# A change to a kernel

A Trainium2 kernel in raw Bass. Each change is traced through the code before it is run; then its result is given, and at the end why.

## The inputs

From the reference program:

~~~python
kernel_name = 'mk_conv_preact_d2_conv_nchw256_r4_310a32'
~~~

The reference program's inputs, by name, type and shape:

~~~text
x: float32 [8, 64, 16, 16]
L0_conv_mask: float32 [8, 1, 32, 32]
L1_conv_weight: float32 [16, 16, 3, 3]
L1_conv_alphas: float32 [1, 16]
L1_conv_betas: float32 [1, 16]
L1_conv_bias: float32 [64]
~~~

## The kernel

This version passes the check below. Parts that the changes do not touch are left out, as marked.

~~~python
from contextlib import ExitStack
import concourse.bass as bass
from concourse import mybir
import numpy as np
N, C, H, W = 8, 64, 16, 16
HW = H * W
UNITS = 2
IPU = 2
G = 8
L = G * G
P = 128
TAPS = 9
R = 4
OC = C // R
BLOCKS = R // 2
GN_EPS = 1e-5
SCALE = 10.0
MASK_SIDE = 32
ROUND = 1.5 * 2.0 ** 23
FILL = {"x": 8, "statistics": 4, "high f of unit 0": 5, "low f of unit 0": 1, "high f of unit 1": 4,
        "low f of unit 1": 3, "sums of unit 0": 2}
F_SCALE = 16.0
Y_SCALE = 16.0
P_SCALE = 256.0
W_SCALE = 256.0
X1_SCALE = F_SCALE * P_SCALE
MIN_NORM2 = (1e-4 * F_SCALE) ** 2
SHIFTS = [(0, 0), (0, 1), (0, -1), (1, 0), (-1, 0), (1, 1), (1, -1), (-1, 1), (-1, -1)]
C_AVG, C_EYE = 0, P
# ... lines 30 to 32 left out
K_DIAG = K_FUSE2 + 3 * P
K_SHIFT = K_DIAG + L
K16_COLS = K_SHIFT + len(SHIFTS) * P
def constants():
# ... lines 37 to 44 left out
    for half in (0, L):
# ... lines 46 to 50 left out
        for n, (s, t) in enumerate(SHIFTS):
            for a in range(G):
                for b in range(G):
                    if 0 <= a - s < G and 0 <= b - t < G:
                        k[half + G * (a - s) + b - t, K_SHIFT + n * P + half + G * a + b] = 1
    return c, k
def build(nc, x, mask, weight, par, c32, k16, out):
    fp32, fp16 = mybir.dt.float32, mybir.dt.float16
    ALU = mybir.AluOpType
    ACT = mybir.ActivationFunctionType
    AX = mybir.AxisListType
    with ExitStack() as ctx:
        def sb(name, *shape, dt=fp32):
            return ctx.enter_context(nc.sbuf_tensor(name, list(shape), dt))
        def sem(name):
            return ctx.enter_context(nc.semaphore(name))
        def per_unit(name, *shape, dt=fp32):
            return [sb(f"{name}{u}", *shape, dt=dt) for u in range(UNITS)]
        xh = per_unit("xh", P, IPU, HW)
        xg = sb("xg", P, UNITS, IPU, HW)
        c_sb = sb("c_sb", P, C32_COLS)
        k_sb = sb("k_sb", P, K16_COLS, dt=fp16)
# ... lines 73 to 90 left out
        class Norm:
            def __init__(self, name):
                self.stats = sb(name + "_stats", P, IPU, 6)
                self.mv = sb(name + "_mv", P, IPU, 2)
                self.mean = sb(name + "_mean", P, IPU)
                self.dif = sb(name + "_dif", P, IPU)
                self.dif2 = sb(name + "_dif2", P, IPU)
                self.var = sb(name + "_var", P, IPU)
                self.ln = sb(name + "_ln", P, IPU)
                self.y0 = sb(name + "_y0", P, IPU)
                self.ya = sb(name + "_ya", P, IPU)
                self.yb = sb(name + "_yb", P, IPU)
                self.rstd = sb(name + "_rstd", P, IPU)
        norm = [[Norm(f"gn{i}{u}") for u in range(UNITS)] for i in range(2)]
        xn = per_unit("xn", P, IPU, L)
        fst = per_unit("fst", P, 3, 2 * IPU, (G + 2) * G, dt=fp16)
        fmv = per_unit("fmv", P, 2 * IPU, 2, (G + 2) ** 2, dt=fp16)
        fq = per_unit("fq", P, IPU, 4, L)
        gdiag = per_unit("gdiag", P, IPU, L)
        n2, n2c, nln, ny0, nya, nyb, rnorm = (per_unit(t, P, IPU) for t in (
            "n2", "n2c", "nln", "ny0", "nya", "nyb", "rnorm"))
        y32 = per_unit("y32", P, IPU, L)
        yh = per_unit("yh", P, IPU, L + 2, dt=fp16)
        yl = per_unit("yl", P, IPU, L + 2, dt=fp16)
        eh = per_unit("eh", P, IPU, (G + 2) * G, dt=fp16)
        el = per_unit("el", P, IPU, (G + 2) * G, dt=fp16)
        z = per_unit("z", P, IPU, L)
        nmax = per_unit("nmax", P, IPU)
        e_sb = per_unit("e_sb", P, IPU, L)
        esum = per_unit("esum", P, IPU)
        erec = per_unit("erec", P, IPU)
        p32 = per_unit("p32", P, IPU, L)
        pst = per_unit("pst", P, 3, 2 * IPU, (G + 2) * G, dt=fp16)
        bh = per_unit("bh", P, IPU, 4, L, dt=fp16)
        bl = per_unit("bl", P, IPU, 4, L, dt=fp16)
        fth = per_unit("fth", P, 4, IPU, C, dt=fp16)
        ftl = per_unit("ftl", P, 4, IPU, C, dt=fp16)
        eye_x1 = sb("eye_x1", P, P)
        x1 = per_unit("x1", P, IPU, HW)
        x1b = per_unit("x1b", P, IPU * HW)
        x2 = per_unit("x2", P, IPU, HW)
        x2h = per_unit("x2h", P, IPU, H + 2, W + 2, dt=fp16)
        x2l = per_unit("x2l", P, IPU, H + 2, W + 2, dt=fp16)
        o_sb = per_unit("o_sb", P, IPU * HW)
        idle = sb("idle", P, 512, dt=fp16)
        bank = [ctx.enter_context(nc.psum_tensor(f"bank{i}", [P, 512], fp32)) for i in range(8)]
        x_in = [sem(f"x_in{u}") for u in range(UNITS)]
        xg_in, c_in, eye_in, k_in, w_in, par_in, mask_in = map(sem, (
            "xg_in", "c_in", "eye_in", "k_in", "w_in", "par_in", "mask_in"))
        stored = [sem(f"stored{u}") for u in range(UNITS)]
        zeros_f, zeros_y, zeros_p, zeros_x2, zeros_w, ones_set = map(sem, (
            "zeros_f", "zeros_y", "zeros_p", "zeros_x2", "zeros_w", "ones_set"))
        idle_set = sem("idle_set")
        pool_step, dve_step, act_step = map(sem, ("pool_step", "dve_step", "act_step"))
        mask_row, mask_bc, keep_ready = map(sem, ("mask_row", "mask_bc", "keep_ready"))
        wden_ready, wrec_ready, walpha_ready = map(sem, ("wden_ready", "wrec_ready", "walpha_ready"))
        wexp_ready, w32_ready, wh_ready, wl_ready = map(sem, ("wexp_ready", "w32_ready", "wh_ready", "wl_ready"))
        moments, groups, var_ready, mean_ready, gn_y0 = map(sem, (
            "moments", "groups", "var_ready", "mean_ready", "gn_y0"))
        xn_ready, fh_center, fl_center, fq_ready = map(sem, ("xn_ready", "fh_center", "fl_center", "fq_ready"))
        f_copied = [[sem(f"f_copied{u}{part}") for part in range(2)] for u in range(UNITS)]
        gram_done, n2_ready, norm_y0, y32_ready, yh_ready, yl_ready = map(sem, (
            "gram_done", "n2_ready", "norm_y0", "y32_ready", "yh_ready", "yl_ready"))
        rnorm_ready = sem("rnorm_ready")
        y1_done, eh_ready, el_ready, y2_done, z_ready, e_ready = map(sem, (
            "y1_done", "eh_ready", "el_ready", "y2_done", "z_ready", "e_ready"))
        p32_ready, ph_center, pl_center = map(sem, ("p32_ready", "ph_center", "pl_center"))
        p_copied = [[sem(f"p_copied{u}{part}") for part in range(2)] for u in range(UNITS)]
        ft_done, fth_ready, ftl_ready, b_done, bh_ready, bl_ready = map(sem, (
            "ft_done", "fth_ready", "ftl_ready", "b_done", "bh_ready", "bl_ready"))
        eye_x1_ready, dec_done, x1_ready, x1b_ready = map(sem, ("eye_x1_ready", "dec_done", "x1_ready", "x1b_ready"))
        x2_ready, x2h_ready, x2l_ready, conv_done, out_ready = map(sem, (
            "x2_ready", "x2h_ready", "x2l_ready", "conv_done", "out_ready"))
        block = ctx.enter_context(nc.Block())
        def half(i):
            return slice(64 * i, 64 * i + 64)
        def rows(ap):
            return ap.rearrange("p i (a b) -> p i a b", b=G)
        def flat(t):
            letters = "abcd"[:len(t.shape) - 1]
            return t[:] if len(letters) == 1 else t[:].rearrange(
                f"p {' '.join(letters)} -> p ({' '.join(letters)})")
        def of(part):
            return slice(IPU * part, IPU * part + IPU)
        def inner(ap):
            side = G + 2
            return ap.rearrange("p i (a b) -> p i a b", b=side)[:, :, 1:side - 1, 1:side - 1]
        u2 = range(UNITS)
        gram_ps = [bank[u][:, 0:IPU * L].rearrange("p (i s) -> p i s", i=IPU) for u in u2]
        y2_ps = gram_ps
# ... lines 181 to 190 left out
        def _(sp):
            xv = x.rearrange("(g u h) c s -> u (h c) g s", u=UNITS, g=2)
            sp.dma_start(xh[0][:, :, :], xv[0]).then_inc(x_in[0], 16)
            sp.dma_start(w_sb[:, :, :], weight).then_inc(w_in, 16)
            sp.dma_start(mask_sb[:, :], mask).then_inc(mask_in, 16)
            sp.dma_start(k_sb[:, :], k16).then_inc(k_in, 16)
            sp.dma_start(c_sb[:, C_EYE:C32_COLS], c32[:, C_EYE:C32_COLS]).then_inc(eye_in, 16)
            xv = x.rearrange("(g i) c s -> g c i s", g=2)
            for g in range(2):
                sp.dma_start(xg[half(g), :, :, :].rearrange("p u h s -> p (u h) s"), xv[g]).then_inc(xg_in, 16)
            ov = out.rearrange("(g u h) c s -> u h g c s", u=UNITS, g=2)
            for u in u2:
                for h in range(IPU):
                    sp.wait_ge(out_ready, IPU * u + h + 1)
                    sp.dma_start(ov[u, h], o_sb[u][:, HW * h:HW * h + HW]).then_inc(stored[u], 16)
            for u in u2:
                sp.wait_ge(stored[u], 32)
        @block.gpsimd
        def _(pool):
            steps = 0
            def link(i):
                nonlocal steps
                i.then_inc(pool_step, 1)
                steps += 1
                pool.wait_ge(pool_step, steps)
            def zero(tiles, done):
                for t in tiles:
                    pool.memset(flat(t).bitcast(fp32), 0.0).then_inc(done, 1)
            zero([idle], idle_set)
            pool.memset(ones[:, :], 1.0).then_inc(ones_set, 1)
            link(pool.memset(mpad[:], 0.0))
            zero(yh + yl + eh + el, zeros_y)
            zero(pst, zeros_p)
            zero([wh, wl], zeros_w)
            pool.wait_ge(mask_in, 16)
            m = mask_sb[:, :].rearrange("p (a r b s) -> p a r b s", a=G, r=4, b=G)
            for s in range(2):
                link(pool.tensor_tensor(mrow[:, :, :, s], m[:, :, 0, :, s], m[:, :, 1, :, s], ALU.add))
            link(pool.tensor_tensor(mcell[:], mrow[:, :, :, 0], mrow[:, :, :, 1], ALU.add))
            link(pool.tensor_scalar(mcell[:], mcell[:], 0.25, ROUND, ALU.mult, ALU.add))
            link(pool.tensor_scalar(mpad[:, 1:G + 1, 1:G + 1], mcell[:], ROUND, 1.0, ALU.subtract, ALU.mult))
            link(pool.tensor_tensor(mh1[:], mpad[:, :, 0:G], mpad[:, :, 1:G + 1], ALU.add))
            link(pool.tensor_tensor(mh2[:], mh1[:], mpad[:, :, 2:G + 2], ALU.add))
            link(pool.tensor_tensor(mv1[:], mh2[:, 0:G, :], mh2[:, 1:G + 1, :], ALU.add))
            link(pool.tensor_tensor(mv2[:], mv1[:], mh2[:, 2:G + 2, :], ALU.add))
            pool.tensor_scalar(mrow1[:, :].rearrange("p (a b) -> p a b", a=G), mv2[:], 0.0, 1.0,
                               ALU.is_equal, ALU.mult).then_inc(mask_row, 1)
            def f_by_parity(u, j):
                for q in range(2):
                    pool.tensor_scalar(
                        fq[u][:, j, 2 * q:2 * q + 2, :].rearrange("p s (a b) -> p s a b", a=G),
                        xh[u][:, j, :].rearrange("p (a r b s) -> p r s a b", a=G, r=2, b=G)[:, q],
                        norm[0][u].mean[:, j:j + 1], norm[0][u].rstd[:, j:j + 1],
                        ALU.subtract, ALU.mult).then_inc(fq_ready, 1)
            pool.wait_ge(xn_ready, 1)
            f_by_parity(0, 0)
            for b in range(BLOCKS):
                pool.wait_ge(wexp_ready, b + 1)
                pool.tensor_scalar(wden[:, b, :], wexp[:, b, :], 1.0, 1.0 / W_SCALE, ALU.add,
                                   ALU.mult).then_inc(wden_ready, 1)
            f_by_parity(0, 1)
            pool.wait_ge(xn_ready, 2)
            for j in range(IPU):
                f_by_parity(1, j)
            zero(x2h + x2l, zeros_x2)
            pool.wait_ge(walpha_ready, BLOCKS)
            for b in range(BLOCKS):
                pool.wait_ge(wrec_ready, 2 * b + 2)
                w3 = lambda t: t[:, b, :].rearrange("p (k o) -> p k o", k=TAPS)
                pool.tensor_tensor(w32[:, :, OC * b:OC * b + OC], w3(walpha), w3(wrec),
                                   ALU.mult).then_inc(w32_ready, 1)
            pool.wait_ge(wh_ready, 4)
            pool.wait_ge(zeros_w, 2)
            pool.wait_ge(zeros_x2, 2 * UNITS)
            for g in range(2):
                for src in range(2):
                    o = BLOCKS * OC * src
                    pool.tensor_tensor(wl[half(g), :, C * g + o:C * g + o + C // 2], w32[half(src), :, :],
                                       wh[half(src), :, C * src + o:C * src + o + C // 2],
                                       ALU.subtract).then_inc(wl_ready, 1)
        @block.scalar
        def _(act):
            act.preload_act_table_set("natural_log_exp_and_others")
            xv = x.rearrange("(g u h) c s -> u (h c) g s", u=UNITS, g=2)
            act.dma_start(c_sb[:, 0:C_EYE], c32[:, 0:C_EYE]).then_inc(c_in, 16)
            act.dma_start(xh[1][:, :, :], xv[1]).then_inc(x_in[1], 16)
            act.dma_start(par_sb[:, :], par).then_inc(par_in, 16)
            steps = 0
            def link(i):
                nonlocal steps
                i.then_inc(act_step, 1)
                steps += 1
                act.wait_ge(act_step, steps)
            def seed(y, v, scratch, scale):
                link(act.activation(scratch[:, :], v[:, :], ACT.Ln, scale=1.0 / scale ** 2))
                return act.activation(y[:, :], scratch[:, :], ACT.Exp, scale=-0.5)
            def gn_seed(i, u):
                n = norm[i][u]
                act.wait_ge(var_ready, UNITS * i + u + 1)
                seed(n.y0, n.var, n.ln, F_SCALE).then_inc(gn_y0, 1)
            def exp_weight(b):
                act.activation(wexp[:, b, :], w_sb[:, :, :].rearrange("p k o -> p (k o)"), ACT.Exp,
                               scale=par_sb[:, BLOCKS + b:BLOCKS + b + 1]).then_inc(wexp_ready, 1)
            def shift_right(t, part):
                return act.activation(rows(t[:, 0, of(part), G:G + L])[:, :, :, 1:G],
                                      rows(t[:, 1, of(part), G:G + L])[:, :, :, 0:G - 1], ACT.Copy)
            def copies_of_f(u, part):
                act.wait_ge((fh_center, fl_center)[part], u + 1)
                shift_right(fst[u], part).then_inc(f_copied[u][part], 1)
                act.activation(inner(fmv[u][half(1), of(part), 1, :]), rows(fst[u][half(1), 1, of(part), G:G + L]),
                               ACT.Copy).then_inc(f_copied[u][part], 1)
            def weight_alpha(b):
                act.activation(walpha[:, b, :], w_sb[:, :, :].rearrange("p k o -> p (k o)"), ACT.Copy,
                               scale=par_sb[:, b:b + 1]).then_inc(walpha_ready, 1)
            def norm_seed(u):
                act.wait_ge(n2_ready, u + 1)
                seed(ny0[u], n2c[u], nln[u], Y_SCALE / F_SCALE).then_inc(norm_y0, 1)
            def high_y1(u):
                act.wait_ge(y1_done, u + 1)
                act.activation(eh[u][:, :, 1:(G + 2) * G - 1], y1_ps[u][:, :, 1:(G + 2) * G - 1],
                               ACT.Copy).then_inc(eh_ready, 1)
            def exp_logits(u):
                act.wait_ge(z_ready, u + 1)
                for i in range(IPU):
                    a = act.activation(e_sb[u][:, i, :], z[u][:, i, :], ACT.Exp, bias=nmax[u][:, i:i + 1],
                                       accum_out=esum[u][:, i:i + 1])
                a.then_inc(e_ready, 1)
            def copies_of_p(u, part):
                act.wait_ge((ph_center, pl_center)[part], u + 1)
                shift_right(pst[u], part).then_inc(p_copied[u][part], 1)
            def high_ft(u):
                act.wait_ge(ft_done, u + 1)
                act.activation(fth[u][:], ft_ps[u], ACT.Copy).then_inc(fth_ready, 1)
            def high_b(u):
                act.wait_ge(b_done, u + 1)
                act.activation(bh[u][:], b_ps[u], ACT.Copy).then_inc(bh_ready, 1)
            def x1_and_bias(u):
                act.wait_ge(x1_ready, 2 * IPU * (u + 1))
                act.activation(x1b[u][:, :], x1[u][:, :, :].rearrange("p i s -> p (i s)"), ACT.Identity,
                               bias=par_sb[:, 2 * BLOCKS:2 * BLOCKS + 1], scale=1.0 / X1_SCALE).then_inc(x1b_ready, 1)
            act.wait_ge(zeros_f, 2 * UNITS)
            gn_seed(0, 0)
            copies_of_f(0, 0)
            copies_of_f(0, 1)
            gn_seed(0, 1)
            act.wait_ge(w_in, 16)
            act.wait_ge(par_in, 16)
            exp_weight(0)
            exp_weight(1)
            copies_of_f(1, 0)
            norm_seed(0)
            copies_of_f(1, 1)
            weight_alpha(0)
            weight_alpha(1)
            act.wait_ge(eye_in, 16)
            act.activation(eye_x1[:], c_sb[:, C_EYE:C_EYE + P], ACT.Copy, scale=X1_SCALE).then_inc(eye_x1_ready, 1)
            act.wait_ge(zeros_y, 4 * UNITS)
            high_y1(0)
            norm_seed(1)
            act.wait_ge(zeros_p, UNITS)
            exp_logits(0)
            copies_of_p(0, 0)
            copies_of_p(0, 1)
            high_y1(1)
            high_ft(0)
# ... lines 356 to 361 left out
            act.wait_ge(zeros_w, 2)
            for g in range(2):
                for src in range(2):
                    o = C * g + BLOCKS * OC * src
                    act.activation(wh[half(g), :, o:o + C // 2], w32[half(src), :, :],
                                   ACT.Copy).then_inc(wh_ready, 1)
            gn_seed(1, 0)
            high_b(1)
            x1_and_bias(0)
            gn_seed(1, 1)
            x1_and_bias(1)
        @block.tensor
        def _(te):
            def gn_groups(i, u):
                te.wait_ge(moments, UNITS * i + u + 1)
                m = norm[i][u].mv[:, :, :].rearrange("p i m -> p (i m)")
                te.matmul(gn_ps[u], c_sb[:, C_AVG:C_AVG + P], m, start=True, stop=True).then_inc(groups, 1)
            def keep_clock(n, ps):
                for _ in range(n):
                    te.matmul(ps, idle[:, 0:P], idle[:, :], start=True, stop=True)
            def gram(u, parts):
                for part_st, part_mv in parts:
                    te.wait_ge(f_copied[u][max(part_st, part_mv)], 4)
                    for k in range(TAPS):
                        for g in range(2):
                            st = fst[u][:, k % 3, IPU * part_st + g, G * (k // 3):G * (k // 3) + L]
                            mv = fmv[u][:, IPU * part_mv + g, :, :].rearrange("p h (a b) -> p h a b", b=G + 2)
                            i = te.matmul(gram_ps[u][half(g), :, :], st,
                                          mv[:, :, k // 3:k // 3 + G, k % 3:k % 3 + G],
                                          start=part_st == part_mv == k == 0, stop=part_st == 1 and k == TAPS - 1)
                return i
            def transpose_f(u, parities):
                te.wait_ge(fq_ready, 2 * IPU * (u + 1))
                for q in parities:
                    for g in range(2):
                        i = te.matmul(ft_ps[u][half(g), q, :, :], fq[u][:, g, q, :],
                                      c_sb[:, C_EYE:C_EYE + P], start=True, stop=True)
                return i
            def fuse1(u, part):
                te.wait_ge((yh_ready, yl_ready)[part], u + 1)
                y = (yh, yl)[part][u]
                for d in range(3):
# ... lines 404 to 409 left out
                    i = te.matmul(y1_ps[u][:, :, G + L:2 * G + L - 1], m, y[:, :, d + 1:d + G],
                                  start=False, stop=last, skip_group_check=True)
                return i
            def fuse2(u, part):
                te.wait_ge((eh_ready, el_ready)[part], u + 1)
                e = (eh, el)[part][u]
                for d in range(3):
                    for h in range(2):
                        i = te.matmul(y2_ps[u][half(h), :, :], e[:, h, G * d:G * d + L],
                                      k_sb[:, K_FUSE2 + d * P:K_FUSE2 + d * P + P],
                                      start=part == d == 0, stop=part == 1 and d == 2)
                return i
            def sum_shifts(u, part, shifts=range(len(SHIFTS))):
                te.wait_ge(p_copied[u][part], 2)
                for n in shifts:
# ... lines 425 to 432 left out
                    for g in range(2):
                        i = te.matmul(b_ps[u][half(g), :, q0:q0 + step * (nq - 1) + 1:step, :],
                                      pst[u][:, 1 - t, IPU * part + g, G * (1 - s):G * (1 - s) + L], sh,
                                      start=part == n == 0, stop=part == 1 and n == len(SHIFTS) - 1)
                return i
            def put_x(u):
                te.wait_ge(eye_x1_ready, 1)
                te.wait_ge(xg_in, 32)
                te.wait_ge(el_ready, u + 1)
                for h in range(IPU):
                    for r in range(2):
                        te.matmul(dec_ps[u][:, h, 2 * r:2 * r + 2, :], eye_x1[:],
                                  xg[:, u, h, :].rearrange("p (a r b s) -> p r s a b", a=G, r=2, b=G)[:, r],
                                  start=h == r == 0, stop=False, skip_group_check=True)
            def deconv_high(u):
                te.wait_ge(fth_ready, u + 1)
                te.wait_ge(ftl_ready, u + 1)
                te.wait_ge(bh_ready, u + 1)
                deconv_part(u, fth[u], bh[u], False)
                deconv_part(u, ftl[u], bh[u], False)
            def deconv_low(u):
                te.wait_ge(bl_ready, u + 1)
                deconv_part(u, fth[u], bl[u], True).then_inc(dec_done, 1)
            def deconv_part(u, ft, b, last):
                for h in range(2):
                    for q in range(4):
                        for g in range(2):
                            i = te.matmul(dec_ps[u][half(g), h, q, :], ft[half(g), q, h, :], b[half(g), h, q, :],
                                          start=False, stop=last, skip_group_check=True)
                return i
            def conv(part, taps=range(TAPS)):
                w, t = ((wh, x2h[0]), (wh, x2l[0]), (wl, x2h[0]))[part]
                for k in taps:
                    i = te.matmul(conv_ps, w[:, k, :], t[:, :, k // 3:k // 3 + H, k % 3:k % 3 + W],
                                  start=part == k == 0, stop=part == 2 and k == TAPS - 1)
                return i
            def conv_image(h):
                for n, (w, t) in enumerate(((wh, x2h[1]), (wh, x2l[1]), (wl, x2h[1]))):
                    if n == 0:
                        te.wait_ge(x2h_ready, IPU + h + 1)
                    if n == 1:
                        te.wait_ge(x2l_ready, 2 + h)
                    for k in range(TAPS):
                        i = te.matmul(conv1_ps[h], w[:, k, :], t[:, h, k // 3:k // 3 + H, k % 3:k % 3 + W],
                                      start=n == k == 0, stop=n == 2 and k == TAPS - 1)
                return i
            te.wait_ge(idle_set, 1)
            keep_clock(FILL["x"], bank[4][:, :])
# ... lines 481 to 486 left out
            keep_clock(FILL["low f of unit 0"], bank[6][:, :])
            gram(0, ((0, 1), (1, 0))).then_inc(gram_done, 1)
            keep_clock(FILL["high f of unit 1"], bank[6][:, :])
            gram(1, ((0, 0),))
# ... lines 491 to 496 left out
            te.wait_ge(mask_row, 1)
            te.wait_ge(mean_ready, UNITS)
            te.matmul(mask_ps, ones[:, :], mrow1[:, :], start=True, stop=True).then_inc(mask_bc, 1)
            gram(1, ((1, 0),)).then_inc(gram_done, 1)
            fuse2(0, 0)
            fuse2(0, 1).then_inc(y2_done, 1)
# ... lines 503 to 530 left out
            conv(1, range(1, TAPS))
            te.wait_ge(wl_ready, 4)
            conv(2).then_inc(conv_done, 1)
            for h in range(IPU):
                conv_image(h).then_inc(conv_done, 1)
        @block.vector
        def _(dve):
            steps = 0
            def link(i):
                nonlocal steps
                i.then_inc(dve_step, 1)
                steps += 1
                dve.wait_ge(dve_step, steps)
            def gn_moments(i, u, src):
                nonlocal steps
                n = norm[i][u]
                for j in range(IPU):
                    dve.bn_stats(n.stats[:, j, :], src[:, j, :]).then_inc(dve_step, 1)
                steps += IPU
                for j in range(IPU):
                    dve.wait_ge(dve_step, steps - IPU + j + 1)
                    a = dve.bn_aggr(n.mv[:, j, :], n.stats[:, j, :])
                a.then_inc(moments, 1)
            def gn_var(i, u, eps):
                n = norm[i][u]
                dve.wait_ge(groups, UNITS * i + u + 1)
                g = gn_ps[u].rearrange("p (i m) -> p i m", m=2)
                link(dve.tensor_tensor(n.dif[:, :], g[:, :, 0], n.mv[:, :, 0], ALU.subtract))
                link(dve.tensor_tensor(n.dif2[:, :], n.dif[:, :], n.dif[:, :], ALU.mult))
                dve.scalar_tensor_tensor(n.var[:, :], n.dif2[:, :], eps, g[:, :, 1],
                                         ALU.add, ALU.add).then_inc(var_ready, 1)
                dve.tensor_copy(n.mean[:, :], g[:, :, 0]).then_inc(mean_ready, 1)
                dve.wait_ge(mean_ready, UNITS * i + u + 1)
            def newton(dst, v, y, a, b, scale):
                link(dve.tensor_tensor(a[:, :], y[:, :], y[:, :], ALU.mult))
                link(dve.scalar_tensor_tensor(b[:, :], a[:, :], -0.5 / scale ** 2, v[:, :], ALU.mult, ALU.mult))
                return dve.scalar_tensor_tensor(dst[:, :], b[:, :], 1.5, y[:, :], ALU.add, ALU.mult)
            def gn_rstd(i, u):
                n = norm[i][u]
                dve.wait_ge(gn_y0, UNITS * i + u + 1)
                link(newton(n.rstd, n.var, n.y0, n.ya, n.yb, F_SCALE))
            def normalise(dst, src, n, j):
                return dve.tensor_scalar(dst, src, n.mean[:, j:j + 1], n.rstd[:, j:j + 1], ALU.subtract, ALU.mult)
            for t in fst + fmv:
                dve.memset(flat(t).bitcast(fp32), 0.0).then_inc(zeros_f, 1)
            def even(u, j):
                return xh[u][:, j, :].rearrange("p (a r b s) -> p a r b s", a=G, r=2, b=G)[:, :, 0, :, 0]
            def shift_left(t, part):
                return dve.tensor_copy(rows(t[:, 2, of(part), G:G + L])[:, :, :, 0:G - 1],
                                       rows(t[:, 1, of(part), G:G + L])[:, :, :, 1:G])
            def copies_of_f(u, part):
                dve.wait_ge((fh_center, fl_center)[part], u + 1)
                shift_left(fst[u], part).then_inc(f_copied[u][part], 1)
                dve.tensor_copy(inner(fmv[u][half(0), of(part), 0, :]),
                                rows(fst[u][half(0), 1, of(part), G:G + L])).then_inc(f_copied[u][part], 1)
            def high_f(u):
                gn_rstd(0, u)
                for j in range(IPU):
                    i = normalise(rows(fst[u][:, 1, 0:IPU, G:G + L])[:, j], even(u, j), norm[0][u], j)
                i.then_inc(fh_center, 1)
                copies_of_f(u, 0)
            def full_f(u):
                for j in range(IPU):
                    i = normalise(xn[u][:, j, :].rearrange("p (a b) -> p a b", a=G), even(u, j), norm[0][u], j)
                i.then_inc(xn_ready, 1)
            def low_f(u):
                dve.wait_ge(xn_ready, u + 1)
                dve.tensor_tensor(fst[u][:, 1, of(1), G:G + L], xn[u][:, :, :], fst[u][:, 1, of(0), G:G + L],
                                  ALU.subtract).then_inc(fl_center, 1)
                copies_of_f(u, 1)
            dve.wait_ge(zeros_f, 2 * UNITS)
            dve.wait_ge(x_in[0], 16)
            gn_moments(0, 0, xh[0])
# ... lines 604 to 611 left out
            def weight_reciprocal(n):
                b, cols = n // 2, slice(n % 2 * TAPS * OC // 2, (n % 2 + 1) * TAPS * OC // 2)
                dve.wait_ge(wden_ready, b + 1)
                dve.reciprocal(wrec[:, b, cols], wden[:, b, cols]).then_inc(wrec_ready, 1)
            inside = slice(1, (G + 2) * G - 1)
            kb = keep_logit[:, :].rearrange("p (i s) -> p i s", i=1).broadcast_to([P, IPU, L])
            def norms(u):
                dve.wait_ge(gram_done, u + 1)
                for j in range(IPU):
                    i = dve.scalar_tensor_tensor(gdiag[u][:, j, :], gram_ps[u][:, j, :], 1.0,
                                                 k_sb[:, K_DIAG:K_DIAG + L], ALU.mult, ALU.mult,
                                                 accum_out=n2[u][:, j:j + 1])
                link(i)
                dve.tensor_scalar(n2c[u][:, :], n2[u][:, :], MIN_NORM2, None, ALU.max).then_inc(n2_ready, 1)
            def inverse_norms(u):
                dve.wait_ge(norm_y0, u + 1)
                newton(rnorm[u], n2c[u], ny0[u], nya[u], nyb[u], Y_SCALE / F_SCALE).then_inc(rnorm_ready, 1)
            def normalise_gram(u):
                dve.wait_ge(rnorm_ready, u + 1)
                r = rnorm[u][:, :].rearrange("p (i s) -> p i s", s=1).broadcast_to([P, IPU, L])
                dve.tensor_tensor(yh[u][:, :, 1:L + 1], gram_ps[u], r, ALU.mult).then_inc(yh_ready, 1)
                dve.tensor_tensor(y32[u][:, :, :], gram_ps[u], r, ALU.mult).then_inc(y32_ready, 1)
            def low_y(u):
                dve.wait_ge(y32_ready, u + 1)
                dve.tensor_tensor(yl[u][:, :, 1:L + 1], y32[u][:, :, :], yh[u][:, :, 1:L + 1],
                                  ALU.subtract).then_inc(yl_ready, 1)
            def low_y1(u):
                dve.wait_ge(eh_ready, u + 1)
                dve.tensor_tensor(el[u][:, :, inside], y1_ps[u][:, :, inside], eh[u][:, :, inside],
                                  ALU.subtract).then_inc(el_ready, 1)
            def logits(u):
                dve.wait_ge(y2_done, u + 1)
                link(dve.tensor_tensor(z[u][:, :, :], y2_ps[u], kb, ALU.mult))
                dve.tensor_reduce(nmax[u][:, :], z[u][:, :, :], AX.X, ALU.max, negate=True).then_inc(z_ready, 1)
            def probabilities(u):
                dve.wait_ge(e_ready, u + 1)
                link(dve.reciprocal(erec[u][:, :], esum[u][:, :]))
                for dst, done in ((pst[u][:, 1, of(0), G:G + L], ph_center), (p32[u][:, :, :], p32_ready)):
                    for j in range(IPU):
                        i = dve.scalar_tensor_tensor(dst[:, j, :], e_sb[u][:, j, :], erec[u][:, j:j + 1],
                                                     keep_prob[:, :], ALU.mult, ALU.mult)
                    i.then_inc(done, 1)
                dve.wait_ge(ph_center, u + 1)
                shift_left(pst[u], 0).then_inc(p_copied[u][0], 1)
            def low_p(u):
                dve.wait_ge(p32_ready, u + 1)
                dve.tensor_tensor(pst[u][:, 1, of(1), G:G + L], p32[u][:, :, :], pst[u][:, 1, of(0), G:G + L],
                                  ALU.subtract).then_inc(pl_center, 1)
                dve.wait_ge(pl_center, u + 1)
                shift_left(pst[u], 1).then_inc(p_copied[u][1], 1)
            def low_ft(u):
                dve.wait_ge(fth_ready, u + 1)
                dve.tensor_tensor(ftl[u][:], ft_ps[u], fth[u][:], ALU.subtract).then_inc(ftl_ready, 1)
            def low_b(u):
                dve.wait_ge(bh_ready, u + 1)
                dve.tensor_tensor(bl[u][:], b_ps[u], bh[u][:], ALU.subtract).then_inc(bl_ready, 1)
            def copy_x1(u, h, r):
                dve.tensor_copy(x1[u][:, h, :].rearrange("p (a r b s) -> p r a b s", a=G, r=2, b=G)[:, r],
                                dec_ps[u][:, h, 2 * r:2 * r + 2, :].rearrange("p s (a b) -> p a b s", a=G)
                                ).then_inc(x1_ready, 1)
            def high_x2(u):
                nonlocal steps
                n = norm[1][u]
                dve.wait_ge(gn_y0, UNITS + u + 1)
                dve.tensor_tensor(n.ya[:, :], n.y0[:, :], n.y0[:, :], ALU.mult).then_inc(dve_step, 1)
                copy_x1(u, 1, 0)
                dve.wait_ge(dve_step, steps + 1)
                dve.scalar_tensor_tensor(n.yb[:, :], n.ya[:, :], -0.5 / F_SCALE ** 2, n.var[:, :],
                                         ALU.mult, ALU.mult).then_inc(dve_step, 1)
                copy_x1(u, 1, 1)
                dve.wait_ge(dve_step, steps + 2)
                steps += 2
                link(dve.scalar_tensor_tensor(n.rstd[:, :], n.yb[:, :], 1.5, n.y0[:, :], ALU.add, ALU.mult))
                dve.wait_ge(zeros_x2, 2 * UNITS)
                dve.wait_ge(x1_ready, 2 * IPU * (u + 1))
                for j in range(IPU):
                    normalise(x2h[u][:, j, 1:H + 1, 1:W + 1], x1[u][:, j, :].rearrange("p (a b) -> p a b", a=H),
                              norm[1][u], j).then_inc(x2h_ready, 1)
            def full_x2(u):
                for j in range(IPU):
                    normalise(x2[u][:, j, :], x1[u][:, j, :], norm[1][u], j).then_inc(x2_ready, 1)
            def low_x2(u, images):
                dve.wait_ge(x2_ready, IPU * u + images.stop)
                dve.tensor_tensor(x2l[u][:, images, 1:H + 1, 1:W + 1],
                                  x2[u][:, images, :].rearrange("p i (a b) -> p i a b", a=H),
                                  x2h[u][:, images, 1:H + 1, 1:W + 1], ALU.subtract).then_inc(x2l_ready, 1)
            dve.wait_ge(k_in, 16)
            dve.wait_ge(zeros_y, 4 * UNITS)
            norms(0)
            full_f(1)
            low_f(1)
            inverse_norms(0)
            normalise_gram(0)
            low_y(0)
            weight_reciprocal(0)
            low_y1(0)
            dve.wait_ge(mask_bc, 1)
            dve.tensor_scalar(keep_logit[:, :], mask_ps, SCALE / Y_SCALE, None, ALU.mult)
            dve.tensor_scalar(keep_prob[:, :], mask_ps, P_SCALE / 4, None, ALU.mult).then_inc(keep_ready, 1)
            norms(1)
            dve.wait_ge(keep_ready, 1)
            logits(0)
            inverse_norms(1)
            normalise_gram(1)
            low_y(1)
            dve.wait_ge(zeros_p, UNITS)
            probabilities(0)
            low_p(0)
            weight_reciprocal(1)
# ... lines 721 to 732 left out
            for r in range(2):
                copy_x1(0, 0, r)
            high_x2(0)
            low_b(1)
# ... lines 737 to 741 left out
            for r in range(2):
                copy_x1(1, 0, r)
            high_x2(1)
            full_x2(1)
            low_x2(1, slice(0, 1))
            low_x2(1, slice(1, 2))
            for n in range(UNITS * IPU):
                u, h = n // IPU, n % IPU
                dve.wait_ge(conv_done, (1, 1, 2, 3)[n])
                dve.wait_ge(x1b_ready, u + 1)
                px = slice(HW * h, HW * h + HW)
                dve.scalar_tensor_tensor(o_sb[u][:, px], (conv_ps[:, px], conv1_ps[h])[u], 1.0 / (F_SCALE * W_SCALE),
                                         x1b[u][:, px], ALU.mult, ALU.add).then_inc(out_ready, 1)
def kernel(**inputs):
    import concourse.bacc as _bacc
# ... lines 757 to 760 left out
    weight = np.tile(a["L1_conv_weight"].transpose(1, 2, 3, 0).reshape(OC, TAPS, OC), (copies, 1, 1))
    grids = [np.repeat(a[k].reshape(2, BLOCKS, R).transpose(0, 2, 1), OC, 1).reshape(P, BLOCKS)
             for k in ("L1_conv_alphas", "L1_conv_betas")]
    par = np.concatenate(grids + [np.tile(a["L1_conv_bias"].reshape(C, 1), (2, 1))], 1)
# ... lines 765 to 774 left out
    args = [nc.dram_tensor(k, v.shape, mybir.dt.from_np(v.dtype), kind="ExternalInput").ap() for k, v in arrays.items()]
    out = nc.dram_tensor("out_dram", (N, C, HW), mybir.dt.float32, kind="ExternalOutput").ap()
    build(nc, *args, out)
    r = _run(nc, [arrays], core_ids=[0])
    return r.results[0]["out_dram"].reshape(N, C, H, W)
~~~

## The check

Each version is built for the chip and then run in the instruction-level simulator with its race detector on. The run must end, and the outputs must be finite and agree with the reference within bounds. A version can fail by a data race, a semaphore race, a deadlock, NaN or inf, wrong values, a read of memory that it has not written, or a refusal by the build. The simulator fills memory that was never written with NaN and refuses most reads of bytes that still belong to an earlier tile.

## Change 1, to the kernel above

~~~diff
--- before.py
+++ after.py
@@ -19,8 +19,8 @@
 ROUND = 1.5 * 2.0 ** 23
 FILL = {"x": 8, "statistics": 4, "high f of unit 0": 5, "low f of unit 0": 1, "high f of unit 1": 4,
         "low f of unit 1": 3, "sums of unit 0": 2}
-F_SCALE = 16.0
-Y_SCALE = 16.0
+F_SCALE = 1.0
+Y_SCALE = 1.0
 P_SCALE = 256.0
 W_SCALE = 256.0
 X1_SCALE = F_SCALE * P_SCALE
@@ -96,10 +96,6 @@
                 self.dif = sb(name + "_dif", P, IPU)
                 self.dif2 = sb(name + "_dif2", P, IPU)
                 self.var = sb(name + "_var", P, IPU)
-                self.ln = sb(name + "_ln", P, IPU)
-                self.y0 = sb(name + "_y0", P, IPU)
-                self.ya = sb(name + "_ya", P, IPU)
-                self.yb = sb(name + "_yb", P, IPU)
                 self.rstd = sb(name + "_rstd", P, IPU)
         norm = [[Norm(f"gn{i}{u}") for u in range(UNITS)] for i in range(2)]
         xn = per_unit("xn", P, IPU, L)
@@ -107,8 +103,8 @@
         fmv = per_unit("fmv", P, 2 * IPU, 2, (G + 2) ** 2, dt=fp16)
         fq = per_unit("fq", P, IPU, 4, L)
         gdiag = per_unit("gdiag", P, IPU, L)
-        n2, n2c, nln, ny0, nya, nyb, rnorm = (per_unit(t, P, IPU) for t in (
-            "n2", "n2c", "nln", "ny0", "nya", "nyb", "rnorm"))
+        n2, n2c, rnorm = (per_unit(t, P, IPU) for t in ("n2", "n2c", "rnorm"))
+        power = sb("power", P, IPU)
         y32 = per_unit("y32", P, IPU, L)
         yh = per_unit("yh", P, IPU, L + 2, dt=fp16)
         yl = per_unit("yl", P, IPU, L + 2, dt=fp16)
@@ -141,16 +137,16 @@
         zeros_f, zeros_y, zeros_p, zeros_x2, zeros_w, ones_set = map(sem, (
             "zeros_f", "zeros_y", "zeros_p", "zeros_x2", "zeros_w", "ones_set"))
         idle_set = sem("idle_set")
-        pool_step, dve_step, act_step = map(sem, ("pool_step", "dve_step", "act_step"))
+        pool_step, dve_step = map(sem, ("pool_step", "dve_step"))
         mask_row, mask_bc, keep_ready = map(sem, ("mask_row", "mask_bc", "keep_ready"))
         wden_ready, wrec_ready, walpha_ready = map(sem, ("wden_ready", "wrec_ready", "walpha_ready"))
         wexp_ready, w32_ready, wh_ready, wl_ready = map(sem, ("wexp_ready", "w32_ready", "wh_ready", "wl_ready"))
-        moments, groups, var_ready, mean_ready, gn_y0 = map(sem, (
-            "moments", "groups", "var_ready", "mean_ready", "gn_y0"))
+        moments, groups, var_ready, mean_ready, rstd_ready = map(sem, (
+            "moments", "groups", "var_ready", "mean_ready", "rstd_ready"))
         xn_ready, fh_center, fl_center, fq_ready = map(sem, ("xn_ready", "fh_center", "fl_center", "fq_ready"))
         f_copied = [[sem(f"f_copied{u}{part}") for part in range(2)] for u in range(UNITS)]
-        gram_done, n2_ready, norm_y0, y32_ready, yh_ready, yl_ready = map(sem, (
-            "gram_done", "n2_ready", "norm_y0", "y32_ready", "yh_ready", "yl_ready"))
+        gram_done, n2_ready, y32_ready, yh_ready, yl_ready = map(sem, (
+            "gram_done", "n2_ready", "y32_ready", "yh_ready", "yl_ready"))
         rnorm_ready = sem("rnorm_ready")
         y1_done, eh_ready, el_ready, y2_done, z_ready, e_ready = map(sem, (
             "y1_done", "eh_ready", "el_ready", "y2_done", "z_ready", "e_ready"))
@@ -216,11 +212,20 @@
             def zero(tiles, done):
                 for t in tiles:
                     pool.memset(flat(t).bitcast(fp32), 0.0).then_inc(done, 1)
+            def gn_rstd(i, u):
+                n = norm[i][u]
+                pool.wait_ge(var_ready, UNITS * i + u + 1)
+                pool.tensor_tensor(n.rstd[:, :], n.var[:, :], power[:, :], ALU.pow).then_inc(rstd_ready, 1)
+            def inverse_norms(u):
+                pool.wait_ge(n2_ready, u + 1)
+                pool.tensor_tensor(rnorm[u][:, :], n2c[u][:, :], power[:, :], ALU.pow).then_inc(rnorm_ready, 1)
             zero([idle], idle_set)
+            link(pool.memset(power[:, :], -0.5))
             pool.memset(ones[:, :], 1.0).then_inc(ones_set, 1)
             link(pool.memset(mpad[:], 0.0))
             zero(yh + yl + eh + el, zeros_y)
             zero(pst, zeros_p)
+            gn_rstd(0, 0)
             zero([wh, wl], zeros_w)
             pool.wait_ge(mask_in, 16)
             m = mask_sb[:, :].rearrange("p (a r b s) -> p a r b s", a=G, r=4, b=G)
@@ -242,8 +247,10 @@
                         xh[u][:, j, :].rearrange("p (a r b s) -> p r s a b", a=G, r=2, b=G)[:, q],
                         norm[0][u].mean[:, j:j + 1], norm[0][u].rstd[:, j:j + 1],
                         ALU.subtract, ALU.mult).then_inc(fq_ready, 1)
+            gn_rstd(0, 1)
             pool.wait_ge(xn_ready, 1)
             f_by_parity(0, 0)
+            inverse_norms(0)
             for b in range(BLOCKS):
                 pool.wait_ge(wexp_ready, b + 1)
                 pool.tensor_scalar(wden[:, b, :], wexp[:, b, :], 1.0, 1.0 / W_SCALE, ALU.add,
@@ -252,6 +259,7 @@
             pool.wait_ge(xn_ready, 2)
             for j in range(IPU):
                 f_by_parity(1, j)
+            inverse_norms(1)
             zero(x2h + x2l, zeros_x2)
             pool.wait_ge(walpha_ready, BLOCKS)
             for b in range(BLOCKS):
@@ -262,12 +270,16 @@
             pool.wait_ge(wh_ready, 4)
             pool.wait_ge(zeros_w, 2)
             pool.wait_ge(zeros_x2, 2 * UNITS)
+            gn_rstd(1, 0)
+            pool.wait_ge(rstd_ready, UNITS + 1)
             for g in range(2):
                 for src in range(2):
                     o = BLOCKS * OC * src
                     pool.tensor_tensor(wl[half(g), :, C * g + o:C * g + o + C // 2], w32[half(src), :, :],
                                        wh[half(src), :, C * src + o:C * src + o + C // 2],
                                        ALU.subtract).then_inc(wl_ready, 1)
+            pool.wait_ge(wl_ready, 4)
+            gn_rstd(1, 1)
         @block.scalar
         def _(act):
             act.preload_act_table_set("natural_log_exp_and_others")
@@ -275,19 +287,6 @@
             act.dma_start(c_sb[:, 0:C_EYE], c32[:, 0:C_EYE]).then_inc(c_in, 16)
             act.dma_start(xh[1][:, :, :], xv[1]).then_inc(x_in[1], 16)
             act.dma_start(par_sb[:, :], par).then_inc(par_in, 16)
-            steps = 0
-            def link(i):
-                nonlocal steps
-                i.then_inc(act_step, 1)
-                steps += 1
-                act.wait_ge(act_step, steps)
-            def seed(y, v, scratch, scale):
-                link(act.activation(scratch[:, :], v[:, :], ACT.Ln, scale=1.0 / scale ** 2))
-                return act.activation(y[:, :], scratch[:, :], ACT.Exp, scale=-0.5)
-            def gn_seed(i, u):
-                n = norm[i][u]
-                act.wait_ge(var_ready, UNITS * i + u + 1)
-                seed(n.y0, n.var, n.ln, F_SCALE).then_inc(gn_y0, 1)
             def exp_weight(b):
                 act.activation(wexp[:, b, :], w_sb[:, :, :].rearrange("p k o -> p (k o)"), ACT.Exp,
                                scale=par_sb[:, BLOCKS + b:BLOCKS + b + 1]).then_inc(wexp_ready, 1)
@@ -302,9 +301,6 @@
             def weight_alpha(b):
                 act.activation(walpha[:, b, :], w_sb[:, :, :].rearrange("p k o -> p (k o)"), ACT.Copy,
                                scale=par_sb[:, b:b + 1]).then_inc(walpha_ready, 1)
-            def norm_seed(u):
-                act.wait_ge(n2_ready, u + 1)
-                seed(ny0[u], n2c[u], nln[u], Y_SCALE / F_SCALE).then_inc(norm_y0, 1)
             def high_y1(u):
                 act.wait_ge(y1_done, u + 1)
                 act.activation(eh[u][:, :, 1:(G + 2) * G - 1], y1_ps[u][:, :, 1:(G + 2) * G - 1],
@@ -329,16 +325,13 @@
                 act.activation(x1b[u][:, :], x1[u][:, :, :].rearrange("p i s -> p (i s)"), ACT.Identity,
                                bias=par_sb[:, 2 * BLOCKS:2 * BLOCKS + 1], scale=1.0 / X1_SCALE).then_inc(x1b_ready, 1)
             act.wait_ge(zeros_f, 2 * UNITS)
-            gn_seed(0, 0)
             copies_of_f(0, 0)
             copies_of_f(0, 1)
-            gn_seed(0, 1)
             act.wait_ge(w_in, 16)
             act.wait_ge(par_in, 16)
             exp_weight(0)
             exp_weight(1)
             copies_of_f(1, 0)
-            norm_seed(0)
             copies_of_f(1, 1)
             weight_alpha(0)
             weight_alpha(1)
@@ -346,7 +339,6 @@
             act.activation(eye_x1[:], c_sb[:, C_EYE:C_EYE + P], ACT.Copy, scale=X1_SCALE).then_inc(eye_x1_ready, 1)
             act.wait_ge(zeros_y, 4 * UNITS)
             high_y1(0)
-            norm_seed(1)
             act.wait_ge(zeros_p, UNITS)
             exp_logits(0)
             copies_of_p(0, 0)
@@ -365,10 +357,8 @@
                     o = C * g + BLOCKS * OC * src
                     act.activation(wh[half(g), :, o:o + C // 2], w32[half(src), :, :],
                                    ACT.Copy).then_inc(wh_ready, 1)
-            gn_seed(1, 0)
             high_b(1)
             x1_and_bias(0)
-            gn_seed(1, 1)
             x1_and_bias(1)
         @block.tensor
         def _(te):
@@ -561,14 +551,8 @@
                                          ALU.add, ALU.add).then_inc(var_ready, 1)
                 dve.tensor_copy(n.mean[:, :], g[:, :, 0]).then_inc(mean_ready, 1)
                 dve.wait_ge(mean_ready, UNITS * i + u + 1)
-            def newton(dst, v, y, a, b, scale):
-                link(dve.tensor_tensor(a[:, :], y[:, :], y[:, :], ALU.mult))
-                link(dve.scalar_tensor_tensor(b[:, :], a[:, :], -0.5 / scale ** 2, v[:, :], ALU.mult, ALU.mult))
-                return dve.scalar_tensor_tensor(dst[:, :], b[:, :], 1.5, y[:, :], ALU.add, ALU.mult)
             def gn_rstd(i, u):
-                n = norm[i][u]
-                dve.wait_ge(gn_y0, UNITS * i + u + 1)
-                link(newton(n.rstd, n.var, n.y0, n.ya, n.yb, F_SCALE))
+                dve.wait_ge(rstd_ready, UNITS * i + u + 1)
             def normalise(dst, src, n, j):
                 return dve.tensor_scalar(dst, src, n.mean[:, j:j + 1], n.rstd[:, j:j + 1], ALU.subtract, ALU.mult)
             for t in fst + fmv:
@@ -623,9 +607,6 @@
                                                  accum_out=n2[u][:, j:j + 1])
                 link(i)
                 dve.tensor_scalar(n2c[u][:, :], n2[u][:, :], MIN_NORM2, None, ALU.max).then_inc(n2_ready, 1)
-            def inverse_norms(u):
-                dve.wait_ge(norm_y0, u + 1)
-                newton(rnorm[u], n2c[u], ny0[u], nya[u], nyb[u], Y_SCALE / F_SCALE).then_inc(rnorm_ready, 1)
             def normalise_gram(u):
                 dve.wait_ge(rnorm_ready, u + 1)
                 r = rnorm[u][:, :].rearrange("p (i s) -> p i s", s=1).broadcast_to([P, IPU, L])
@@ -670,18 +651,9 @@
                                 dec_ps[u][:, h, 2 * r:2 * r + 2, :].rearrange("p s (a b) -> p a b s", a=G)
                                 ).then_inc(x1_ready, 1)
             def high_x2(u):
-                nonlocal steps
-                n = norm[1][u]
-                dve.wait_ge(gn_y0, UNITS + u + 1)
-                dve.tensor_tensor(n.ya[:, :], n.y0[:, :], n.y0[:, :], ALU.mult).then_inc(dve_step, 1)
-                copy_x1(u, 1, 0)
-                dve.wait_ge(dve_step, steps + 1)
-                dve.scalar_tensor_tensor(n.yb[:, :], n.ya[:, :], -0.5 / F_SCALE ** 2, n.var[:, :],
-                                         ALU.mult, ALU.mult).then_inc(dve_step, 1)
-                copy_x1(u, 1, 1)
-                dve.wait_ge(dve_step, steps + 2)
-                steps += 2
-                link(dve.scalar_tensor_tensor(n.rstd[:, :], n.yb[:, :], 1.5, n.y0[:, :], ALU.add, ALU.mult))
+                gn_rstd(1, u)
+                for r in range(2):
+                    copy_x1(u, 1, r)
                 dve.wait_ge(zeros_x2, 2 * UNITS)
                 dve.wait_ge(x1_ready, 2 * IPU * (u + 1))
                 for j in range(IPU):
@@ -700,7 +672,6 @@
             norms(0)
             full_f(1)
             low_f(1)
-            inverse_norms(0)
             normalise_gram(0)
             low_y(0)
             weight_reciprocal(0)
@@ -711,7 +682,6 @@
             norms(1)
             dve.wait_ge(keep_ready, 1)
             logits(0)
-            inverse_norms(1)
             normalise_gram(1)
             low_y(1)
             dve.wait_ge(zeros_p, UNITS)
~~~

### Trace

1. Hunks in order.
- `F_SCALE`, `Y_SCALE` go from 16 to 1; `X1_SCALE` becomes 256 and `MIN_NORM2` 1e-8.
- `Norm` loses `ln`, `y0`, `ya`, `yb`; `nln`, `ny0`, `nya`, `nyb` go; `power` [128, 2] fp32 is new.
- Semaphores `act_step`, `gn_y0`, `norm_y0` go; `rstd_ready` is new.
- GpSimd gains `gn_rstd`, `inverse_norms`, the `power` memset, four `gn_rstd` calls, two `inverse_norms` calls, and waits on `rstd_ready` and `wl_ready`.
- ScalarE loses `link`, `seed`, `gn_seed`, `norm_seed` and their calls.
- VectorE loses `newton` and `inverse_norms`; `gn_rstd` becomes a wait; `high_x2` becomes that wait plus two `copy_x1`.

2. Algebra. The old seed was `Exp(-0.5*Ln(v/scale^2))` = scale/sqrt(v), and the Newton step converges to the same value. With scale 1 the target is v^-0.5, which `pow` with -0.5 gives. For the norms the old scale was `Y_SCALE / F_SCALE`, which was 1 and stays 1: gram/sqrt(n2) now carries factor 1 instead of 16. `keep_logit` uses `SCALE / Y_SCALE` = 10, so the logits are unchanged. The floor `(1e-4 * F_SCALE) ** 2` follows. The output factor `1.0 / (F_SCALE * W_SCALE)` and the x1 factor `1.0 / X1_SCALE` follow as well. The eps passed to `gn_var` and parts of `constants` are left out, so their use of the scales cannot be checked.

3. Does scale 1 lose the low halves? A normalised value near 1 has an fp16 high part with residual up to 2^-11 or so. The low part then lies near or below 2^-14, where fp16 spacing is 2^-24. The absolute error of high plus low is about 3e-8. Over roughly 576 products per gram entry it adds about 1e-6 before division by a norm near 24. The logit factor 10 keeps this far below 1e-4. Large y values near 24 keep the same relative split. p and the weights keep scale 256. Even if subnormals were flushed (the Trainium skill does not say for the matmul path), f would err by at most 6e-5 per element. No overflow appears, since every affected fp16 quantity shrinks by 16.

4. Operands of the new instruction. `pool.tensor_tensor(n.rstd, n.var, power, ALU.pow)`: all three are SBUF, fp32, [128, 2], so the ban on GpSimd touching PSUM is respected. `n.var` comes from `gn_ps`, but VectorE writes it to SBUF. Whether GpSimd takes `pow` in this form is not something the Trainium skill states; nothing printed speaks against it. The base is positive: var is a variance sum plus eps, and n2c is at least 1e-8. So no NaN from a negative or zero base.

5. `power`: written by `link(pool.memset(power[:, :], -0.5))`, whose link waits `pool_step >= 1` before anything later. The Trainium skill's GPSIMD reference warns that consecutive Pool instructions are no barrier between cores; here the semaphore wait stands between writer and readers. The next link takes count 2, and the helper keeps the numbering.

6. Is `var` complete when GpSimd reads it? `var_ready` is attached to the VectorE instruction writing `n.var`, and the waits are 1, 2, 3, 4 for (0,0), (0,1), (1,0), (1,1). Each Norm object has its own `var`, so nothing overwrites it. `n2c` carries `n2_ready` on its own write, with waits 1 and 2. Both are closed.

7. Readers of `rstd`. VectorE waits `rstd_ready` 1 and 2 in `high_f`, and 3 and 4 in `high_x2`; `full_f` and `full_x2` follow on that queue. GpSimd `f_by_parity(0, 0)` waits `xn_ready` 1, which VectorE raises only after its own `rstd_ready` wait, so the chain closes through another engine. `f_by_parity(1, ...)` has `xn_ready` 2. `rnorm` is read behind `rnorm_ready` 1 and 2.

8. Can an increment of `rstd_ready` be taken for another? All four come from one queue, in the order of the values waited for, and the Trainium skill's PSUM page calls the GpSimd queue strict FIFO. Cores may overlap across instructions, but completion requires all eight cores. Later ones are also tied down: GpSimd waits `rstd_ready >= 3` before the wl work and `wl_ready >= 4` before `gn_rstd(1, 1)`. Between the first two stand the linked mask steps. `rnorm_ready` 1 and 2 are separated by `n2_ready` 2, which VectorE raises in `norms(1)` after `normalise_gram(0)` has passed `rnorm_ready` 1.

9. Deadlock, first part. GpSimd stops at `var_ready` 1 after the zeros for y and p. That needs `moments`, a matmul, and before it `idle_set`, given earlier. `gn_rstd(0, 1)` comes after the mask chain, needing only `mask_in`; unit 1's statistics need x and the averaging constants. TensorE's lines between are partly left out. `inverse_norms(0)` needs `gram_done` 1, from `f_copied`, from ScalarE and VectorE, neither of which now waits on GpSimd beyond `rstd_ready`. `zeros_y` precedes it.

10. `inverse_norms(1)` needs `norms(1)`. Before that VectorE needs `wden_ready` 1, `eh_ready` 1 and `mask_bc`. GpSimd has issued both `wden` instructions, `mask_row` and all eight fq increments by then, so even a `transpose_f(1)` hidden ahead would be satisfied. VectorE later needs `rnorm_ready` 2 only after `logits(0)`. No cycle.

11. `gn_rstd(1, 0)` sits behind `wrec_ready` 4, `wh_ready` 4. Could VectorE be stuck in `high_x2(0)` before giving `wrec_ready` 4? The old `gn_seed(1, 0)` stood on ScalarE after the four wh copies of `w32`, so `gn_y0` 3 already hung on w32 and therefore on the reciprocals. The dependency set is the same. wl now waits for `var_ready` 3, but the printed `wl_ready` wait is just before `conv(2)`, which needs x2 anyway. `gn_rstd(1, 1)` follows wl, and wl does not need `var_ready` 4. It drains.

12. Waits lost with removed blocks. ScalarE: the waits on `var_ready`, `n2_ready`, `act_step`; remaining ScalarE work has its own waits: `fh_center`/`fl_center`, `w_in`, `par_in`, `eye_in`, `y1_done`, `z_ready`, `zeros_y`, `zeros_p`. VectorE: the waits on `gn_y0` and `norm_y0`, and the `dve_step` links. Of their neighbours, `low_f` waits `xn_ready`, `low_y` waits `y32_ready` (later than yh), `normalise` reads a mean closed by `mean_ready`, and x2h waits `zeros_x2` and `x1_ready` 4 or 8. `high_x2` no longer adds to `steps` and no longer increments `dve_step`, so the count stays consistent.

13. PSUM. `bank[0]` is rewritten by `fuse2(0, 0)` behind `eh_ready`, which follows fuse1 and so `yl_ready`, after both gram reads. That chain does not use a removed semaphore. High and low y1 reads still go one after the other by `eh_ready`. Hidden bank maps are not judged.

14. Weighing. Data, counts and cycles all close on printed lines. The riskiest new access is GpSimd's `pow` on `n.var` and `power`, closed by the `var_ready` wait and the `pool_step` link; what remains is builder acceptance of `pow` and hidden uses of the scales. The forecast is that this version passes.

Verdict before the run: it passes the check (chance of passing: 83 in 100).

### Result

The version passed the check. It also gave the right result on a Trainium2 chip.

## Why change 1 passed

A near version failed with a data race:

~~~text
RaceCondition: Serialization hazard (Pool instruction with Q7 core 4 reading SBUF partitions 64-79 then Pool instruction with Q7 core 0 reading SBUF partitions 64-79): the earlier instruction is Pool instruction #52 and engine Pool is only synchronized with Pool instructions through #51 when the current instruction issues; two Q7 cores both reading, or both writing, the same 16 SBUF partitions at the same time can corrupt data and hang the Pool engine (seen on trn2 hardware). Make the Pool engine wait for the earlier instruction's completion before it issues the current one.
Earlier instruction:
[cut]
~~~

From that version to this one:

~~~diff
--- before.py
+++ after.py
@@ -272,4 +272,5 @@
             pool.wait_ge(zeros_x2, 2 * UNITS)
             gn_rstd(1, 0)
+            pool.wait_ge(rstd_ready, UNITS + 1)
             for g in range(2):
                 for src in range(2):
@@ -278,4 +279,5 @@
                                        wh[half(src), :, C * src + o:C * src + o + C // 2],
                                        ALU.subtract).then_inc(wl_ready, 1)
+            pool.wait_ge(wl_ready, 4)
             gn_rstd(1, 1)
         @block.scalar
~~~

The riskiest place is where `gn_rstd(1, 0)` and `gn_rstd(1, 1)` surround the `wl` loop on Pool. Q7 cores count from an operand's start partition, as the message's core numbers show. `gn_rstd` covers 128 partitions from 0, so core 4 reads 64-79. A `wl` subtraction with `src` 1 reads `w32[half(1), :, :]`, which starts at 64, so core 0 reads 64-79. Different tensors do not help, because the conflict is over partitions.

`pool.wait_ge(rstd_ready, UNITS + 1)` waits for 3, so `gn_rstd(1, 0)` has completed before the loop. `pool.wait_ge(wl_ready, 4)` drains all four subtractions before `gn_rstd(1, 1)`, which would meet the same conflict in reverse.

The near version lacks exactly these two waits. Its message, core 4 reading 64-79 and then core 0 reading 64-79, likely pairs `gn_rstd(1, 0)` (#52) with the `g` 0, `src` 1 subtraction. The order fits only the first gap; removing the second wait alone is not run. The message supplies the rule that two cores reading the same 16 partitions can corrupt data or hang Pool. The GPSIMD page supplies that consecutive Pool instructions are no barrier. In the passing kernel before the change, no 128-partition instruction stood between the `wh_ready` wait and the loop, or after it.

The trace in hindsight. The forecast was right, but the deciding hazard was never examined. Step 8 quotes both waits only as order for `rstd_ready` increments, and step 11 looks at the same stretch of code only for deadlock; the real work of the waits is keeping two Q7 cores off partitions 64-79. Step 5 cites the no-barrier warning for `power` alone.

Step 3 is false: "The low part then lies near or below 2^-14". With a residual up to 2^-11, as it says itself, the low part can be eight times 2^-14.

Step 14 is too strong where it says "Data, counts and cycles all close on printed lines", and it names `pow` on `n.var` and `power` as the riskiest access, when the riskiest was the pairing of `gn_rstd` with the `wl` loop. Step 7 rests on the left-out calls of `high_f` and `full_f(0)`; steps 9, 10 and 13 lean on left-out TensorE lines, and step 2 on the unseen eps. The result settles the doubts on `pow` for Pool, the hidden scales and the accuracy at scale 1.

To carry over. When a Pool instruction on all partitions is put next to Pool instructions whose operands start at partition 64, work out which Q7 core touches each 16-partition block, reads included, and look for a completion wait on both sides.
